# A change to a kernel

A Trainium2 kernel in Tile for eight cores. Each change is traced through the code before it is run; then its result is given, and at the end why.

## The reference

~~~python
import numpy as np
import jax
import jax.numpy as jnp
def _softmax(x, axis=-1):
    return jax.nn.softmax(x, axis=axis)
def _gelu(x):
    return jax.nn.gelu(x, approximate=True)
def _silu(x):
    return jax.nn.silu(x)
def _sigmoid(x):
    return jax.nn.sigmoid(x)
def _layernorm(x, axis=-1, eps=1e-05):
    m = jnp.mean(x, axis=axis, keepdims=True)
    v = jnp.var(x, axis=axis, keepdims=True)
    return (x - m) / jnp.sqrt(v + eps)
def _scatter_add(tgt, idx, src, axis=0):
    return tgt.at[idx].add(src)
def _segment_sum(src, seg, n):
    return jax.ops.segment_sum(src, seg, n)
kernel_name = 'mk_xattn_ffn_d1_seqx_r2_4f4bd9'
def setup_float32(seed: int=0):
    np.random.seed(seed)
    _w = jnp.asarray
    def _rec_inputs():
        import jax
        import jax.numpy as jnp
        _rk = jax.random.key(0)
        x = -0.000125 + 0.9999 * jax.random.normal(jax.random.fold_in(_rk, 1), (8, 512, 2048), jnp.float32)
        _lenS = 512 - jax.random.randint(jax.random.fold_in(_rk, 7), (8,), 0, max(1, 512 // 4) + 1, jnp.int32)
        _lenS2 = 512 - jax.random.randint(jax.random.fold_in(_rk, 8), (8,), 0, max(1, 512 // 4) + 1, jnp.int32)
        _ctx_4096P = jax.random.normal(jax.random.fold_in(_rk, 11), (8, 16, 2048), jnp.float32)
        _ctx_4096c = jax.random.dirichlet(jax.random.fold_in(_rk, 511), 0.3 * jnp.ones((16,), jnp.float32), (8, 512))
        _ctx_4096t = jnp.einsum('bsk,bkd->bsd', _ctx_4096c, _ctx_4096P)
        _ctx_4096t = _ctx_4096t * jax.lax.rsqrt(jnp.mean(jnp.square(_ctx_4096t)) + 1e-12) * 0.953939
        ctx_4096 = -1.52775e-05 + 0.999936 * (_ctx_4096t + 0.3 * jax.random.normal(jax.random.fold_in(_rk, 611), (8, 512, 2048), jnp.float32))
        return (x, ctx_4096)
    x, ctx_4096 = _rec_inputs()
    def _L0_xattn_setup():
        import jax, jax.numpy as jnp
        import numpy as np
        H = 8
        C = 2
        def _autocorrelation(Q, K, V):
            B, L, D = Q.shape
            d = D // H
            q = Q.reshape(B, L, H, d).transpose(0, 2, 1, 3)
            k = K.reshape(B, L, H, d).transpose(0, 2, 1, 3)
            v = V.reshape(B, L, H, d).transpose(0, 2, 1, 3)
            qf = jnp.fft.fft(q, axis=2)
            kf = jnp.fft.fft(k, axis=2)
            corr = jnp.fft.ifft(qf * jnp.conj(kf), axis=2).real
            topk = int(C * np.log(L))
            w, idx = jax.lax.top_k(corr.transpose(0, 1, 3, 2), topk)
            w = jax.nn.softmax(w, axis=-1)
            pos = jnp.arange(L)[:, None]
            out = jnp.zeros_like(v)
            for i in range(topk):
                g = jnp.minimum(idx[:, :, None, :, i] + pos, L - 1)
                out = out + w[:, :, None, :, i] * jnp.take_along_axis(v, g, axis=2)
            return out.transpose(0, 2, 1, 3).reshape(B, L, D)
        key = jax.random.key(0)
        k1, k2, k3 = jax.random.split(key, 3)
        B, L, D = (16, 256, 2048)
        Q = jax.random.normal(k1, (B, L, D), dtype=jnp.float32)
        K = jax.random.normal(k2, (B, L, D), dtype=jnp.float32)
        V = jax.random.normal(k3, (B, L, D), dtype=jnp.float32)
        return {'Q': Q, 'K': K, 'V': V}
    _L0_xattn_all = _L0_xattn_setup()
    _L0_xattn_in = {k: v for k, v in _L0_xattn_all.items() if k in ()}
    del _L0_xattn_all
    def _L0_ffn_setup():
        import jax, jax.numpy as jnp
        import numpy as np
        IN_F = 2048
        OUT_F = 2048
        RANK = 8
        NUM_EXPERTS = 64
        TOP_K = 16
        ROUTER_DIM = 16
        ALPHA = 32
        SCALING = ALPHA / TOP_K
        BOTTLENECK = NUM_EXPERTS * RANK
        key = jax.random.key(0)
        ks = jax.random.split(key, 5)
        x = jax.random.normal(ks[0], (4, 2048, IN_F), dtype=jnp.float32)
        bound_a = float(np.sqrt(6.0 / IN_F))
        A_w = jax.random.uniform(ks[1], (BOTTLENECK, IN_F), jnp.float32, -bound_a, bound_a)
        B_w = jax.random.normal(ks[2], (OUT_F, BOTTLENECK), dtype=jnp.float32) * 0.02
        Wq_w = jax.random.normal(ks[3], (ROUTER_DIM, IN_F), dtype=jnp.float32) * 0.02
        keys = jax.random.normal(ks[4], (NUM_EXPERTS, ROUTER_DIM), dtype=jnp.float32) * 0.01
        return {'x': x, 'A_w': A_w, 'B_w': B_w, 'Wq_w': Wq_w, 'keys': keys}
    _L0_ffn_all = _L0_ffn_setup()
    _L0_ffn_in = {k: v for k, v in _L0_ffn_all.items() if k in ('A_w', 'B_w', 'Wq_w', 'keys')}
    del _L0_ffn_all
    return {'x': x, 'ctx_4096': ctx_4096, 'L0_ffn_A_w': _L0_ffn_in['A_w'], 'L0_ffn_B_w': _L0_ffn_in['B_w'], 'L0_ffn_Wq_w': _L0_ffn_in['Wq_w'], 'L0_ffn_keys': _L0_ffn_in['keys']}
def reference_float32(x, ctx_4096, L0_ffn_A_w, L0_ffn_B_w, L0_ffn_Wq_w, L0_ffn_keys):
    import jax
    import jax.numpy as jnp
    def _L0_xattn_ref(Q, K, V):
        import jax, jax.numpy as jnp
        import numpy as np
        H = 8
        C = 2
        def _autocorrelation(Q, K, V):
            B, L, D = Q.shape
            d = D // H
            q = Q.reshape(B, L, H, d).transpose(0, 2, 1, 3)
            k = K.reshape(B, L, H, d).transpose(0, 2, 1, 3)
            v = V.reshape(B, L, H, d).transpose(0, 2, 1, 3)
            qf = jnp.fft.fft(q, axis=2)
            kf = jnp.fft.fft(k, axis=2)
            corr = jnp.fft.ifft(qf * jnp.conj(kf), axis=2).real
            topk = int(C * np.log(L))
            w, idx = jax.lax.top_k(corr.transpose(0, 1, 3, 2), topk)
            w = jax.nn.softmax(w, axis=-1)
            pos = jnp.arange(L)[:, None]
            out = jnp.zeros_like(v)
            for i in range(topk):
                g = jnp.minimum(idx[:, :, None, :, i] + pos, L - 1)
                out = out + w[:, :, None, :, i] * jnp.take_along_axis(v, g, axis=2)
            return out.transpose(0, 2, 1, 3).reshape(B, L, D)
        return _autocorrelation(Q, K, V)
    def _L0_ffn_ref(x, A_w, B_w, Wq_w, keys):
        import jax, jax.numpy as jnp
        import numpy as np
        IN_F = 2048
        OUT_F = 2048
        RANK = 8
        NUM_EXPERTS = 64
        TOP_K = 16
        ROUTER_DIM = 16
        ALPHA = 32
        SCALING = ALPHA / TOP_K
        BOTTLENECK = NUM_EXPERTS * RANK
        q = jnp.einsum('bsd,rd->bsr', x, Wq_w)
        scores = jnp.einsum('bsr,er->bse', q, keys)
        top_vals, top_idx = jax.lax.top_k(scores, TOP_K)
        top_w = jax.nn.softmax(top_vals, axis=-1)
        gate = jnp.sum(jax.nn.one_hot(top_idx, NUM_EXPERTS, dtype=top_w.dtype) * top_w[..., None], axis=-2)
        z = jnp.einsum('bsd,nd->bsn', x, A_w)
        z = z.reshape(*z.shape[:-1], NUM_EXPERTS, RANK)
        z_gated = (z * gate[..., None]).reshape(*z.shape[:-2], BOTTLENECK)
        out = jnp.einsum('bsn,on->bso', z_gated, B_w) * SCALING
        return out
    x = x + _L0_xattn_ref(_layernorm(x, axis=-1), ctx_4096, ctx_4096)
    x = x + _L0_ffn_ref(_layernorm(x, axis=-1), L0_ffn_A_w, L0_ffn_B_w, L0_ffn_Wq_w, L0_ffn_keys)
    return x
_drawn_inputs = setup_float32
def setup_float32(seed=0):
    import zlib
    import numpy as np
    out = dict(_drawn_inputs(seed))
    spreads = {}
    factors = {}
    for name, (base, spread) in spreads.items():
        noise = np.random.default_rng([zlib.crc32(name.encode()), seed]).standard_normal(out[name].shape)
        drawn = base * np.exp(spread * noise) if base else spread * noise
        out[name] = jnp.asarray(drawn.astype(out[name].dtype))
    for name, factor in factors.items():
        out[name] = (out[name] * factor).astype(out[name].dtype)
    return out
def setup_inputs():
    return {k: jnp.asarray(v).astype(jnp.bfloat16) for k, v in setup_float32(0).items()}
def reference(**inputs):
    out = reference_float32(**{k: v.astype(jnp.float32) for k, v in inputs.items()})
    return jax.tree.map(lambda v: v.astype(jnp.bfloat16), out)
~~~

## The kernel

This version passes the check below.

~~~python
import contextlib
import ml_dtypes
import numpy as np
import concourse.bass as bass
import concourse.tile as tile
from concourse import mybir
from concourse.replica_groups import get_dma_mask_from_physical
from concourse.libnrt import PhysicalAddress, logical_to_physical_core_id
F32 = mybir.dt.float32
I32 = mybir.dt.int32
F16 = mybir.dt.float16
BF16 = mybir.dt.bfloat16
ACT = mybir.ActivationFunctionType
ALU = mybir.AluOpType
AX = mybir.AxisListType
N = 512
D = 2048
CH = ((0, 256), (512, 512), (1024, 512), (1536, 512), (256, 256))
NCH = len(CH)
RSC = 64.0
def input_shard_spec():
    return {
        "x": (("core_a", "core_b", "hbm"), None, None),
        "ctx_4096": (("core_a", "core_b", "hbm"), None, None),
    }
def _mats():
    j = np.arange(256)
    f = np.arange(256)
    th0 = 2 * np.pi * f / N
    fs = f.astype(np.float64)
    fs[0] = 256
    ths = 2 * np.pi * fs / N
    th1 = 2 * np.pi * (f + 0.5) / N
    fwd = np.stack(
        [
            np.cos(np.outer(j + 0.5, th0)),
            np.sin(np.outer(j + 0.5, ths)),
            np.cos(np.outer(j + 0.5, th1)),
            np.sin(np.outer(j + 0.5, th1)),
        ]
    )
    cn = -2 * fwd[2].sum(0)
    c0 = np.zeros(256)
    c0[0] = 512
    tau = np.concatenate([np.arange(255, -1, -1), np.arange(256, N)]) - 1.0
    ir = 2 * np.cos(np.outer(th0, tau))
    ir[0] = 1
    ii = -2 * np.sin(np.outer(ths, tau))
    ii[0] = -np.cos(np.pi * tau)
    ic = np.concatenate([ir, ii]) * 1024 / N
    u = 256.0 - np.arange(256)
    w = 32 / (2 * N)
    a1 = 2 * np.cos(np.outer(th0, u))
    a1[0] = 1
    a2 = -2 * np.sin(np.outer(th1, u))
    b1 = -2 * np.sin(np.outer(ths, u))
    b1[0] = 0
    b2 = 2 * np.cos(np.outer(th1, u))
    b1[:, 0] = 0
    b2[:, 0] = 0
    ny = np.cos(np.pi * u)
    fwd = fwd.reshape(4, 2, 128, 256).transpose(2, 0, 1, 3)
    ic = ic.reshape(4, 128, N).transpose(1, 0, 2)
    inv = np.stack([np.concatenate([a1, a2]), np.concatenate([b1, b2])]) * w
    inv = inv.reshape(2, 4, 128, 256).transpose(2, 0, 1, 3)
    rows = np.concatenate([c0, cn, ny * w])[None]
    eye = np.eye(128)
    sq = np.stack([eye, -eye], axis=1)
    sqb = np.stack([eye, eye[::-1]], axis=1)
    h = np.float16
    return (
        np.ascontiguousarray(fwd).astype(h),
        np.ascontiguousarray(ic).astype(h),
        np.ascontiguousarray(inv).astype(h),
        rows.astype(h),
        np.ascontiguousarray(sq).astype(h),
        np.ascontiguousarray(sqb).astype(ml_dtypes.bfloat16),
    )
def kernel(tc, ins, outs):
    nc = tc.nc
    x, ctx = ins["x"], ins["ctx_4096"]
    Aw, Bw, Wq, keys = (ins["L0_ffn_" + k] for k in ("A_w", "B_w", "Wq_w", "keys"))
    out = outs[0]
    V, S, T, G, Y_ = nc.vector, nc.scalar, nc.tensor, nc.gpsimd, nc.sync
    pid = Y_.partition_id()
    h_fwd, h_ic, h_inv, h_rows, h_sq, h_sqb = [nc.inline_tensor(m, name=f"cmat{i}") for i, m in enumerate(_mats())]
    with tc.sbuf_pool(name="cst", bufs=1) as cst:
        rows = cst.tile([1, 768], F16, name="rows")
        sq = cst.tile([128, 2, 128], F16, name="sq")
        sqb = cst.tile([128, 2, 128], BF16, name="sqb")
        x1 = cst.tile([128, 4, D], BF16, name="x1")
        RT = cst.tile([128, 16, 65], F16, name="RT")
        keysn = cst.tile([64, 16], BF16, name="keysn")
        keysT = cst.tile([16, 64], F16, name="keysT")
        st1 = cst.tile([128, 4, 4, 6], F32, name="st1")
        xT = cst.tile([128, 4, 16, 129], BF16, name="xT")
        avg = cst.tile([128, 128], F16, name="avg")
        am = cst.tile([128, 64], F16, name="am")
        mv1 = cst.tile([128, 4, 2], F32, name="mv1")
        mh = cst.tile([128, 4], F32, name="mh")
        rs1 = cst.tile([128, 4], F32, name="rs1")
        nb1 = cst.tile([128, 4], F32, name="nb1")
        Ib, Jb = sqb[:, 0], sqb[:, 1]
        phf = tc.sbuf_pool(name="phf", bufs=1, side="right")
        pf = phf.__enter__()
        ph1 = tc.sbuf_pool(name="ph1", bufs=1)
        p1 = ph1.__enter__()
        fwd = p1.tile([128, 4, 2, 256], F16, name="fwd")
        ic = p1.tile([128, 4, N], F16, name="ic")
        inv = p1.tile([128, 2, 4, 256], F16, name="inv")
        v511 = p1.tile([1, D], BF16, name="v511")
        cxt = []
        ci = cst.tile([128, 8], I32, name="ci")
        ci2 = cst.tile([128, 16], I32, name="ci2")
        xi = cst.tile([128, 2], I32, name="xi")
        G.iota(xi[:], pattern=[[-128, 2]], base=255, channel_multiplier=-1)
        G.iota(ci2[:], pattern=[[-1024, 2], [1, 8]], base=2032, channel_multiplier=-8)
        G.iota(ci[:], pattern=[[-512, 2], [1, 4]], base=1016, channel_multiplier=-4)
        def gather(dst, src, idx):
            G.indirect_dma_start(out=dst, out_offset=None, in_=src, in_offset=bass.IndirectOffsetOnAxis(ap=idx, axis=0))
        def load_ctx(c):
            c0, w = CH[c]
            t = pf.tile([128, 4, w], BF16, name="cx", bufs=2)
            src = ctx[0].rearrange("t (c w) -> (t c) w", w=w)
            idx, per = (ci, 4) if w == 512 else (ci2, 8)
            for a in range(2):
                n = 128 - a
                j = a * per + c0 // w
                gather(t[0:n, a], src, idx[0:n, j : j + 1])
            Y_.dma_start(out=t[127:128, 1], in_=ctx[0, 511:512, c0 : c0 + w])
            Y_.dma_start(out=t[:, 2:4], in_=ctx[0, 255:511, c0 : c0 + w].rearrange("(a p) c -> p a c", p=128))
            return t
        xmq = pf.tile([128, 2, D], BF16, name="xmq")
        Y_.dma_start(out=xmq[:, 0], in_=x[0, 256:384, :])
        Y_.dma_start(out=xmq[:, 1], in_=x[0, 384:512, :])
        gather(x1[:, 0], x[0], xi[:, 0:1])
        cxt.append(load_ctx(0))
        gather(x1[:, 1], x[0], xi[:, 1:2])
        Y_.dma_start(out=rows[:], in_=h_rows[:, :])
        Y_.dma_start(out=v511[:], in_=ctx[0, 511:512, :])
        Y_.dma_start(out=keysn[:], in_=keys[:, :])
        Y_.dma_start(out=sq[:], in_=h_sq[:, :, :])
        for o in range(2):
            Y_.dma_start(out=fwd[:, 2 * o : 2 * o + 2], in_=h_fwd[:, 2 * o : 2 * o + 2])
        cxt.append(load_ctx(1))
        Y_.dma_start(out=ic[:], in_=h_ic[:, :, :])
        Y_.dma_start(out=inv[:], in_=h_inv[:, :, :, :])
        Y_.dma_start(out=x1[0:1, 2], in_=x[0, 511:512, :])
        Y_.dma_start(out=x1[1:128, 2], in_=x[0, 256:383, :])
        Y_.dma_start(out=x1[:, 3], in_=x[0, 383:511, :])
        Y_.dma_start(out=sqb[:], in_=h_sqb[:, :, :])
        wqn = xT[0:16, 3]
        Y_.dma_start(out=wqn[:, :, 0:128], in_=Wq[:, :].rearrange("r (a b) -> r a b", b=128))
        G.memset(mh[:], -0.5)
        G.memset(avg[:], 1.0 / 64)
        G.memset(xT[:, 0, :, 128:129], 1.0)
        G.memset(RT[:, :, 64:65], 1.0)
        pp = tc.psum_pool(name="pp", bufs=1, reuse_waits="tile")
        ps = pp.__enter__()
        def dft(dst, tag, ring, part, src, cs, scale, corr=None):
            m = 2 * ring + part
            def step(f):
                p = ps.tile([128, cs.stop - cs.start], F32, name=tag, bufs=2)
                fs = slice(f * 128, (f + 1) * 128)
                last = corr is None or (ring == 0 and f == 1)
                for k in range(2):
                    T.matmul(p[:], fwd[:, m, k, fs], src[:, k], start=(k == 0), stop=(k == 1 and last))
                if not last:
                    T.matmul(p[:], rows[0:1, 256 * ring + f * 128 : 256 * ring + (f + 1) * 128], v511[0:1, cs], start=False, stop=True)
                S.activation(dst[:, f], p[:], ACT.Copy, scale=scale)
            return [lambda: step(0), lambda: step(1)]
        def half(eng, tag, dst, a, b, c, d, add):
            t = (pf if tag == "ptmp" else p1).tile([128, 2, dst.shape[-1]], F16, name=tag, bufs=2)
            eng.tensor_mul(dst, a, b)
            eng.tensor_mul(t[:], c, d)
            (eng.tensor_add if add else eng.tensor_sub)(dst, dst, t[:])
        def xq(s):
            return x1[:, s] if s < 2 else xmq[:, s - 2]
        kk, Ps, cko = {}, {}, {}
        def keo(c):
            w, t = CH[c][1], cxt[c]
            ke = pf.tile([128, 2, w], F16, name="ke", bufs=2)
            ko = pf.tile([128, 2, w], F16, name="ko", bufs=2)
            E = V if c == 1 else G
            E.tensor_add(ke[:], t[:, 2:4], t[:, 0:2])
            E.tensor_sub(ko[:], t[:, 2:4], t[:, 0:2])
            cko[c] = ke, ko
        def kdft(c):
            c0, w = CH[c]
            cs = slice(c0, c0 + w)
            ke, ko = cko[c]
            kh = p1.tile([128, 9, w], F16, name="kh", bufs=3)
            Cp, Ck, Sk, Cn, Sn = kh[:, 0:3:2], kh[:, 1:3], kh[:, 3:5], kh[:, 5:7], kh[:, 7:9]
            kk[c] = Ck, Sk, Cp, Cn, Sn
            def fix():
                G.tensor_copy(kh[:, 0], kh[:, 1])
                G.tensor_copy(kh[0:1, 0], kh[0:1, 3])
                G.memset(kh[0:1, 3], 0.0)
            cc = dft(Ck, "mf", 0, 0, ke, cs, 1 / 32, corr=True)
            ss = dft(Sk, "mf", 0, 1, ko, cs, 1 / 32)
            s0 = ss[0]
            ss[0] = lambda: (s0(), fix())
            return cc + ss + dft(Cn, "mf", 1, 0, ke, cs, 1 / 32, corr=True) + dft(Sn, "mf", 1, 1, ko, cs, 1 / 32)
        def qpre(c):
            c0, w = CH[c]
            cs = slice(c0, c0 + w)
            qn = pf.tile([128, 4, w], F16, name="qn", bufs=1)
            for s in range(4):
                if c > 1 and s > 1:
                    S.activation(qn[:, s], xq(s)[:, cs], ACT.Identity, bias=nb1[:, s : s + 1], scale=rs1[:, s : s + 1])
                else:
                    V.tensor_scalar(qn[:, s], xq(s)[:, cs], rs1[:, s : s + 1], nb1[:, s : s + 1], ALU.mult, ALU.add)
            qe = pf.tile([128, 2, w], F16, name="qe", bufs=2)
            qo = pf.tile([128, 2, w], F16, name="qo", bufs=2)
            V.tensor_add(qe[:], qn[:, 2:4], qn[:, 0:2])
            ei = (V if c < 2 else G).tensor_sub(qo[:], qn[:, 2:4], qn[:, 0:2])
            qh = pf.tile([128, 2, 2, w], F16, name="qh", bufs=2)
            cko[c] = qe, qo, qh
            return ei
        def qdft(c):
            c0, w = CH[c]
            cs = slice(c0, c0 + w)
            qe, qo, qh = cko[c]
            return dft(qh[:, 0], "mf", 0, 0, qe, cs, 1 / 32) + dft(qh[:, 1], "mf", 0, 1, qo, cs, 1 / 32)
        def qprod(c):
            Ck, Sk, Cp, Cn, Sn = kk[c]
            qh = cko[c][2]
            P = p1.tile([128, 2, 2, CH[c][1]], F16, name="P", bufs=2)
            Ps[c] = P
            return [
                lambda: half(V, "ptmp", P[:, 0], qh[:, 0], Ck, qh[:, 1], Sk, True),
                lambda: half(V, "ptmp", P[:, 1], qh[:, 0], Sk, qh[:, 1], Cp, False),
            ]
        wts, tst = {}, {}
        def corr(c, i):
            cp = ps.tile([128, N], F32, name="cp", bufs=3)
            tst[c, i] = cp
            for k in range(4):
                T.matmul(cp[:], Ps[c][:, k // 2, k % 2, i * 128 : i * 128 + 128], ic[:, k], start=(k == 0), stop=(k == 3))
        def top(c, i):
            cp = tst[c, i]
            m16 = p1.tile([128, 16], F32, name="m16", bufs=3)
            scr = p1.tile([128, N], F32, name="scr", bufs=2)
            nb = p1.tile([128, 2], F32, name="sm", bufs=3)
            ew = p1.tile([128, N], F16, name="ew", bufs=3)
            V.max(m16[:, 0:8], cp[:])
            V.tensor_scalar(nb[:, 0:1], m16[:, 0:1], -1.0, None, ALU.mult)
            V.match_replace(scr[:], m16[:, 0:8], cp[:], -3.0e38)
            S.activation(ew[:], cp[:], ACT.Exp, bias=nb[:, 0:1])
            V.max(m16[:, 8:16], scr[:])
            tst[c, i] = cp, ew, m16, nb[:, 1:2]
        def maskw(c, i):
            cp, ew, m16, lz = tst[c, i]
            sg = p1.tile([128, N], F16, name="sg", bufs=3)
            dg = p1.tile([128, 2, 128], F16, name="dg", bufs=3)
            V.scalar_tensor_tensor(sg[:], cp[:], m16[:, 11:12], ew[:], ALU.is_ge, ALU.mult, accum_out=lz)
            V.reciprocal(lz, lz)
            S.activation(dg[:], sq[:], ACT.Copy, scale=lz)
            tst[c, i] = sg, dg
        def flip(c, i):
            sg, dg = tst[c, i]
            if i == 0:
                wts[c] = p1.tile([128, 4, CH[c][1]], F16, name="wt", bufs=2)
            wp = ps.tile([128, 4, 128], F32, name="wp", bufs=1)
            for o in range(2):
                for a in range(2):
                    M = sg[:, 256 + a * 128 : 384 + a * 128]
                    F = sg[:, a * 128 : a * 128 + 128]
                    T.matmul(wp[:, 2 * o + a], M, dg[:, 0], start=True, stop=False)
                    T.matmul(wp[:, 2 * o + a], F, dg[:, o], start=False, stop=True)
            S.activation(wts[c][:, :, i * 128 : i * 128 + 128], wp[:], ACT.Copy)
        bk = {}
        def wdft(c):
            c0, w = CH[c]
            cs = slice(c0, c0 + w)
            wt = wts[c]
            wh = p1.tile([128, 4, 2, w], F16, name="wh", bufs=2)
            bk[c] = wh
            r = []
            t2 = "mf" if c == NCH - 1 else "mb"
            for ring in (1, 0):
                r += dft(wh[:, 2 * ring], "mb", ring, 0, wt[:, 0:2], cs, 1.0)
                r += dft(wh[:, 2 * ring + 1], t2, ring, 1, wt[:, 2:4], cs, 1.0)
            return r
        def yprod(c):
            w = CH[c][1]
            Ck, Sk, Cp, Cn, Sn = kk[c]
            wh = bk[c]
            Y = p1.tile([128, 4, 2, w], F16, name="Y", bufs=2)
            bk[c] = Y
            zt = p1.tile([128, 2, w], F16, name="gtmp", bufs=2)
            return [
                lambda: G.tensor_mul(Y[:, 1], Cn, wh[:, 3]),
                lambda: half(V, "ytmp", Y[:, 3], Cn, wh[:, 2], Sn, wh[:, 3], True),
                lambda: G.tensor_mul(zt[:], Sn, wh[:, 2]),
                lambda: half(V, "ytmp", Y[:, 2], Cp, wh[:, 1], Sk, wh[:, 0], False),
                lambda: G.tensor_sub(Y[:, 1], Y[:, 1], zt[:]),
                lambda: half(V, "ytmp", Y[:, 0], Ck, wh[:, 0], Sk, wh[:, 1], True),
            ]
        def inverse(c):
            c0, w = CH[c]
            Y = bk[c]
            tab = p1.tile([128, 2, 2, w], F16, name="tab", bufs=2)
            bk[c] = tab
            def step(ab, i):
                isl = slice(i * 128, (i + 1) * 128)
                pa = ps.tile([128, w], F32, name="mb", bufs=2)
                if ab == 0:
                    T.matmul(pa[:], rows[0:1, 512 + i * 128 : 640 + i * 128], Y[0:1, 2, 0], start=True, stop=False)
                for k in range(4):
                    T.matmul(pa[:], inv[:, ab, k, isl], Y[:, 2 * ab + k // 2, k % 2], start=(k == 0 and ab == 1), stop=(k == 3))
                S.activation(tab[:, ab, i], pa[:], ACT.Copy)
            return [lambda ab=ab, i=i: step(ab, i) for ab in (1, 0) for i in range(2)]
        def finish(c):
            c0, w = CH[c]
            cs = slice(c0, c0 + w)
            tab = bk[c]
            ts = p1.tile([128, 2, w], F16, name="ts", bufs=1)
            if c == NCH - 1:
                with tc.high_priority():
                    V.tensor_add(ts[:, 0], tab[:, 0, 0], tab[:, 1, 0])
                    V.tensor_add(x1[:, 0, cs], x1[:, 0, cs], ts[:, 0])
                    turn(c, ((0,),))
                V.tensor_add(ts[:, 1], tab[:, 0, 1], tab[:, 1, 1])
            else:
                V.tensor_add(ts[:], tab[:, 0], tab[:, 1])
            V.tensor_sub(tab[:, 0], tab[:, 0], tab[:, 1])
            (V if c >= NCH - 2 else G).tensor_copy(tab[0:1, 0, 0], v511[0:1, cs])
            a = 1 if c == NCH - 1 else 0
            V.tensor_add(x1[:, a:2, cs], x1[:, a:2, cs], ts[:, a:2])
            rest = lambda: (G if c <= NCH - 2 else V).tensor_add(x1[:, 2:4, cs], x1[:, 2:4, cs], tab[:, 0])
            if c != NCH - 2:
                rest()
            return rest
        def turn(c, groups=((0, 1), (2, 3)), pool=None, tag="mf"):
            c0, w = CH[c]
            nk = w // 128
            for rr in groups:
                nr = len(rr)
                tp = (pool or ps).tile([128, nr, nk, 128], BF16, name=tag, bufs=2)
                for i, r in enumerate(rr):
                    for k in range(nk):
                        ch = c0 + k * 128
                        T.transpose(tp[:, i, k], x1[:, r, ch : ch + 128], Jb if r < 2 else Ib)
                S.copy(xT[:, rr[0] : rr[0] + nr, c0 // 128 : c0 // 128 + nk, 0:128], tp[:])
        late = [CH[-1][0] // 128 + i for i in range(CH[-1][1] // 128)]
        KO = [k for k in range(16) if k not in late] + late
        hd = {}
        def scores(r, ks):
            sp = hd[r][0]
            for k in ks:
                xk = xT[:, r, k, 0:128]
                if r != 2:
                    T.matmul(sp[:, 128:256], xk, xk, start=(k == KO[0]), stop=False)
                T.matmul(sp[:, 0:65], xk, RT[:, k], start=(r == 2 and k == KO[0]), stop=(k == KO[-1]))
        def zt(r, n):
            zp = hd[r][1]
            if r == 2:
                return hd[r][1 + n // 2][:, n % 2]
            return zp[:, n] if r > 0 or n < 3 else hd[r][2]
        def zs(r, ks, ns=range(4)):
            nt = 128 if r > 0 else 129
            whole = ks == KO or r == 2
            for n in ns:
                for k in ks:
                    T.matmul(
                        zt(r, n),
                        AT[:, k, n * 128 : (n + 1) * 128],
                        xT[:, r, k, 0:nt],
                        start=((whole or n in (0, 3)) and k == KO[0]),
                        stop=((whole or n >= 2) and k == KO[-1]),
                    )
        def centre():
            p = ps.tile([128, 64], F32, name="mf", bufs=2)
            for k in range(16):
                T.matmul(p[:], avg[:], RT[:, k, 0:64], start=(k == 0), stop=(k == 15))
            S.activation(am[:], p[:], ACT.Copy, scale=64.0 / D)
            G.tensor_sub(RT[:, :, 0:64], RT[:, :, 0:64], am[:].unsqueeze(1).to_broadcast([128, 16, 64]))
        with tc.high_priority():
            sq1 = cst.tile([128, 4], F32, name="sq1")
            def sums(src, mean, square):
                n = src.shape[-1]
                for f, scale, acc in ((ACT.Copy, 1.0 / n, mean), (ACT.Square, n**-0.5, square)):
                    jk = pf.tile([128, 4, 512], F16, name="qn", bufs=1)
                    jk = jk[:].rearrange("p a b -> p (a b)")[:, 0:n]
                    S.activation(jk, src, f, scale=scale, accum_out=acc)
            sums(xq(3), mv1[:, 3, 0:1], sq1[:, 3:4])
            sums(xq(1)[:, 1536:2048], sq1[:, 0:1], sq1[:, 1:2])
            G.memset(st1[:, 1, 3, 0:4:3], 256.0)
            for s, n in ((2, 4), (0, 4), (1, 3)):
                for g in range(n):
                    V.bn_stats(st1[:, s, g], xq(s)[:, g * 512 : (g + 1) * 512])
                if s == 1:
                    V.tensor_copy(st1[:, 1, 3, 1:6:3], sq1[:, 0:1].to_broadcast([128, 2]))
                    V.scalar_tensor_tensor(sq1[:, 1:2], sq1[:, 0:1], sq1[:, 0:1], sq1[:, 1:2], ALU.mult, ALU.subtract)
                    V.tensor_scalar(st1[:, 1, 3, 2:6:3], sq1[:, 1:2].to_broadcast([128, 2]), -256.0, None, ALU.mult)
                V.bn_aggr(mv1[:, s], st1[:, s])
            V.scalar_tensor_tensor(sq1[:, 2:3], mv1[:, 3, 0:1], mv1[:, 3, 0:1], sq1[:, 3:4], ALU.mult, ALU.subtract)
            V.tensor_scalar(mv1[:, 3, 1:2], sq1[:, 2:3], -1.0, None, ALU.mult)
            V.tensor_scalar(rs1[:], mv1[:, :, 1], 1e-5, None, ALU.add)
            powi = G.tensor_tensor(rs1[:], rs1[:], mh[:], op=ALU.pow)
            nbi = V.scalar_tensor_tensor(nb1[:], mv1[:, :, 0], -1.0, rs1[:], ALU.mult, ALU.mult)
        def run(steps):
            for f in steps:
                f()
        def span(steps, i, n):
            return steps[len(steps) * i // n : len(steps) * (i + 1) // n]
        def router_weights():
            kp = ps.tile([16, 64], BF16, name="mb", bufs=2)
            T.transpose(kp[:], keysn[:], Ib[0:64, 0:64])
            V.tensor_copy(keysT[:], kp[:])
            for g in range(2):
                rp = ps.tile([128, 8, 64], F32, name="mb", bufs=2)
                for k in range(8):
                    T.matmul(rp[:, k], wqn[:, g * 8 + k, 0:128], keysT[:], start=True, stop=True)
                S.activation(RT[:, g * 8 : g * 8 + 8, 0:64], rp[:], ACT.Copy, scale=RSC)
        def load_weights():
            phf.__exit__(None, None, None)
            phw = tc.sbuf_pool(name="phw", bufs=1, side="right", reuse_waits="tile")
            pw = phw.__enter__()
            AT = pw.tile([128, 16, N], BF16, name="AT")
            BT = pw.tile([128, 4, D], BF16, name="BT")
            Y_.dma_start_transpose(out=AT[:], in_=Aw[:, :])
            Y_.dma_start_transpose(out=BT[:], in_=Bw[:, :])
            return phw, AT, BT
        if True:
            keo(0)
            with tc.issue_after(powi.ins):
                run(kdft(0))
            qi = qpre(0)
            run(qdft(0))
            run(qprod(0))
            warm = ps.tile([128, 2, 128], F32, name="wp", bufs=1)
            for _ in range(70):
                T.matmul(warm[:], avg[:], avg[:].unsqueeze(1).to_broadcast([128, 2, 128]), start=True, stop=True)
            with tc.issue_after(qi.ins):
                keo(1)
            for c in range(NCH - 1):
                nt = CH[c][1] // 128
                nxt, prv = c + 1 < NCH, c > 0
                if c == 0:
                    corr(c, 0)
                ks = kdft(c + 1) if nxt else []
                ws = wdft(c - 1) if prv else []
                ys, qs, iv, qp = [], [], [], []
                for i in range(nt):
                    if i + 1 < nt:
                        corr(c, i + 1)
                    top(c, i)
                    if i == 0:
                        run(ws)
                        run(ks[:2])
                    if i == nt // 2 - 1:
                        run(ks[2:])
                        if prv:
                            ys = yprod(c - 1)
                            run(ys[:2])
                        if nxt:
                            qi = qpre(c + 1)
                            qs = qdft(c + 1)
                    if i == nt // 2:
                        run(qs)
                        run(ys[2:4])
                    if i > 0:
                        flip(c, i - 1)
                    if i == nt - 1:
                        run(ys[4:])
                        if nxt:
                            qp = qprod(c + 1)
                            run(qp[:1])
                        if prv:
                            iv = inverse(c - 1)
                            run(iv[:2])
                    maskw(c, i)
                run(qp[1:])
                run(iv[2:])
                flip(c, nt - 1)
                if nxt:
                    corr(c + 1, 0)
                if prv:
                    finish(c - 1)
                    turn(c - 1)
                if c == 0:
                    router_weights()
                if c + 2 < NCH:
                    with tc.issue_after((qi if c > 0 else powi).ins):
                        cxt.append(load_ctx(c + 2))
                        keo(c + 2)
                if c + 2 == NCH:
                    phw, AT, BT = load_weights()
            c = NCH - 1
            corr(c, 1)
            top(c, 0)
            ws = wdft(c - 1)
            run(ws[:4])
            top(c, 1)
            run(ws[4:])
            maskw(c, 0)
            maskw(c, 1)
            flip(c, 0)
            flip(c, 1)
            ys = yprod(c - 1)
            run(ys)
            iv = inverse(c - 1)
            ws = wdft(c)
            run(ws[:1] + iv[:1] + ws[1:4] + iv[1:2] + ws[4:])
            run(iv[2:])
            run(yprod(c))
            centre()
            rest = finish(c - 1)
            turn(c - 1, ((0,),))
            run(inverse(c))
            hd[0] = (
                ps.tile([128, 256], F32, name="cp", bufs=3),
                ps.tile([128, 3, 129], F32, name="cp", bufs=3),
                ps.tile([128, 129], F32, name="cp", bufs=3),
            )
            scores(0, KO[:14])
            zs(0, KO[:10])
            rest()
            finish(c)
            scores(0, KO[14:])
            hd[2] = [ps.tile([128, 256], F32, name="mb", bufs=2), ps.tile([128, 2, 128], F32, name="mb", bufs=2)]
        ph1.__exit__(None, None, None)
        with tc.sbuf_pool(name="ph2", bufs=1, reuse_waits="tile") as p2:
            quarters = [(0, 512), (512, 1024), (1024, 1536), (1536, 2048)]
            order = (0, 2, 1, 3)
            pieces = {r: quarters for r in order}
            pieces[0] = [(0, 256), (256, 512)] + quarters[1:]
            land = {(r, lo): p2.tile([128, 7, hi - lo], BF16, name=f"land{r}_{lo}") for r in order for lo, hi in pieces[r]}
            lands = [t[:] for t in land.values()]
            os = [p2.tile([128, D], BF16, name=f"o{r}") for r in range(4)]
            mv2 = p2.tile([128, 4, 5], F32, name="mv2")
            asum = p2.tile([128, 4], F32, name="asum")
            gates_of = {}
            queue, held = [], []
            def gates(r):
                sp = hd[r][0]
                sc = p2.tile([128, 3, 64], F32, name="scs", bufs=2)
                m8 = p2.tile([128, 20], F32, name="m8", bufs=2)
                jk = p2.tile([128, 128], F32, name="jk", bufs=1)
                sqs, nm, rr, r2, mu = (mv2[:, r, i : i + 1] for i in range(5))
                if r != 2:
                    V.tensor_tensor_reduce(jk[:], sp[:, 128:256], Ib, RSC * RSC / D, RSC * RSC * 1e-5, ALU.mult, ALU.add, sqs)
                else:
                    V.reduce_sum(sqs, pr[:], axis=AX.X)
                    V.tensor_scalar(sqs, sqs, RSC * RSC * 1e-5, None, ALU.add)
                V.tensor_scalar(nm, sp[:, 64:65], -RSC * RSC / D / D, None, ALU.mult)
                V.scalar_tensor_tensor(rr, sp[:, 64:65], nm, sqs, ALU.mult, ALU.add)
                G.tensor_tensor(rr, rr, mh[:, 0:1], op=ALU.pow)
                V.tensor_scalar(mu, sp[:, 64:65], -64.0 / D, None, ALU.mult)
                dmu = p2.tile([128, 128], F16, name="dmu", bufs=1)
                V.tensor_scalar(dmu[:], sq[:, 0], mu, None, ALU.mult)
                mp = ps.tile([128, 512], F32, name="wp", bufs=1)[:, 0:128]
                T.matmul(mp, avg[:], dmu[:], start=True, stop=True)
                V.max(m8[:, 0:8], sp[:, 0:64])
                V.tensor_scalar(sc[:, 0], sp[:, 0:64], m8[:, 0:1], None, ALU.subtract)
                V.match_replace(sc[:, 1], m8[:, 0:8], sp[:, 0:64], -3.0e38)
                m2i = V.max(m8[:, 8:16], sc[:, 1])
                ex = S.activation(sc[:, 2], sc[:, 0], ACT.Exp, scale=rr)
                mub = p2.tile([128, 128], F32, name="mub", bufs=2)
                with tc.issue_after(ex.ins):
                    S.copy(mub[:], mp)
                with tc.issue_after(m2i.ins):
                    V.tensor_scalar(r2, rr, 2.0 * RSC, None, ALU.mult)
                V.scalar_tensor_tensor(sc[:, 1], sp[:, 0:64], m8[:, 15:16], sc[:, 2], ALU.is_ge, ALU.mult, accum_out=m8[:, 17:18])
                V.reciprocal(m8[:, 18:19], m8[:, 17:18])
                ge = p2.tile([128, 64, 8], BF16, name="ge", bufs=2)
                gi = V.tensor_scalar(ge[:], sc[:, 1].unsqueeze(2).to_broadcast([128, 64, 8]), m8[:, 18:19], r2, ALU.mult, ALU.mult)
                gp = ps.tile([128, 512], F32, name="wp", bufs=1)[:].rearrange("p (n t) -> p n t", n=4)
                gef = ge[:].rearrange("p e r -> p (e r)")
                for n in range(4):
                    T.matmul(gp[:, n], gef[:, n * 128 : (n + 1) * 128], Ib, start=True, stop=True)
                gates_of[r] = mub, gp, gi.ins
            def ffn(r, between):
                mub, gp, gi = gates_of[r]
                zf = p2.tile([128, 4, 128], F32, name="zf", bufs=1)
                zg = p2.tile([128, 4, 128], BF16, name="zg", bufs=2)
                cut = 2 if r > 0 else 4
                for m in range(0, 4, cut):
                    for n in range(m, m + cut):
                        z = zt(r, n)
                        a = z[:, 128:129] if r == 0 else asum[:, n : n + 1]
                        with tc.issue_after(gi) if n > 0 else contextlib.nullcontext():
                            V.scalar_tensor_tensor(zf[:, n], mub[:], a, z[:, 0:128], ALU.mult, ALU.add)
                    for n in range(m, m + cut, 2):
                        zi = V.tensor_mul(zg[:, n : n + 2], zf[:, n : n + 2], gp[:, n : n + 2])
                if r == 0:
                    with tc.issue_after(zi.ins):
                        V.tensor_copy(asum[:, 0:3], hd[0][1][:, :, 128])
                        V.tensor_copy(asum[:, 3:4], hd[0][2][:, 128:129])
                o = os[r]
                for q in range(4):
                    cuts = [c for c in pieces[r] if c[0] // 512 == q]
                    for lo, hi in cuts:
                        early = q == 1 or (r == 0 and lo == 0)
                        po = ps.tile([128, hi - lo], F32, name="cp" if early else "mf", bufs=3 if early else 2)[:]
                        with tc.issue_after(pi.ins) if (r == 0 and 0 < lo <= 1024) or (r == 2 and lo == 512) else contextlib.nullcontext():
                            for n in range(4):
                                pi = T.matmul(po, zg[:, n], BT[:, n, lo:hi], start=(n == 0), stop=(n == 3 and r >= 2))
                        if r < 2:
                            pi = T.matmul(po, Jb, x1[:, r, lo:hi], start=False, stop=True)
                            S.copy(o[:, lo:hi], po)
                        else:
                            V.tensor_add(o[:, lo:hi], po, x1[:, r, lo:hi])
                        send(o[:, lo:hi], land[r, lo])
                        queue.append((o[:, lo:hi].unsqueeze(1), slice(0, 1), r, slice(lo, hi)))
                        held.append((land[r, lo][:], slice(1, 8), r, slice(lo, hi)))
                        if r > 0 or q >= 1:
                            n = 1 if r > 0 or q == 1 else 4
                            if r == 0 and q == 1:
                                queue[:0] = held[:1]
                            else:
                                queue.extend(held[:n])
                            del held[:n]
                        for st in queue:
                            store(*st)
                        queue.clear()
                    if q == 0:
                        q0i = pi
                    if q == 0 and r == 0:
                        with tc.issue_after(pi.ins):
                            scores(2, KO[10:])
                    if q == (2 if r == 2 else 1):
                        between(q0i.ins)
                    if q == 2 and r == 0:
                        hd[2].append(ps.tile([128, 2, 128], F32, name="cp", bufs=3))
                    if q == 2 and r == 0:
                        with tc.issue_after(q0i.ins):
                            zs(2, KO[14:], (0,))
                            zs(2, KO, (1,))
                    if q == 3 and r == 0:
                        zs(2, KO, (2, 3))
                for st in held:
                    store(*st)
                held.clear()
            def store(src, ranks, r, cols):
                if r < 2:
                    parts = [(0, 128, 128 - 128 * r)]
                elif r == 3:
                    parts = [(0, 128, 383)]
                else:
                    parts = [(0, 1, 511), (1, 112, 256), (113, 15, 368)]
                for p0, n, t0 in parts:
                    Y_.dma_start(
                        out=out[ranks, t0 : t0 + n, cols].rearrange("b t c -> t b c"),
                        in_=src[p0 : p0 + n],
                        cond=(pid == 0),
                    )
            sent = [0]
            def send(src, dst):
                sem = cc.sems[sent[0]]
                for arm in tc.SwitchCoreId([mybir.EngineType.Pool], n=256):
                    rank = arm.logical % 8
                    l0 = arm.logical - rank
                    pas = [
                        PhysicalAddress.from_phys(logical_to_physical_core_id(l0 + k, arm.node_id_4), node_id=arm.node_id_4)
                        for k in range(8)
                    ]
                    pa = pas[0]
                    masks = [get_dma_mask_from_physical(p.phys, pa.phys) for p in pas]
                    if rank == 0:
                        if sent[0] == 0:
                            cc.wait_entry_barrier(synchronizes=lands)
                        cc.wait_inc(sem, sum(m.bit_count() for m in masks[1:]), acquire=[dst[:]])
                    else:
                        cc.remote_dma(
                            dst[:, rank - 1],
                            src,
                            remote_sem=sem,
                            pid=pa.pnc,
                            routing_id=pa.rid,
                            local_sem=cc.sems[len(lands)],
                            dma_engine_mask=masks[rank],
                        )
                        if sent[0] == len(lands) - 1:
                            cc.wait_inc(cc.sems[len(lands)], masks[rank].bit_count() * len(lands), acquire_for_writing=[t[:] for t in os])
                sent[0] += 1
            with tc.collective(replica_groups=[list(range(8))], shared_outs=lands, sems=len(lands) + 1) as cc:
                gates(0)
                zs(0, KO[10:])
                j2 = os[3][:, 0:512]
                pr = cst.tile([128, 4], F32, name="pr")
                for i in range(4):
                    S.activation(j2, x1[:, 2, i * 512 : (i + 1) * 512], ACT.Square, scale=RSC / D**0.5, accum_out=pr[:, i : i + 1])
                turn(NCH - 2, ((2, 3), (1,)))
                turn(NCH - 1, ((2,), (1,), (3,)))
                scores(2, KO[:10])
                zs(2, KO[:14], (0,))
                for r, nx in zip(order, order[1:] + (None,)):
                    if nx is None:
                        ffn(r, lambda q0i: None)
                        break
                    if nx != 2:
                        tag, n = ("cp", 3) if nx == 1 else ("mb", 2)
                        hd[nx] = (ps.tile([128, 256], F32, name=tag, bufs=n), ps.tile([128, 4, 128], F32, name=tag, bufs=n))
                    def between(q0i):
                        if nx != 2:
                            with tc.issue_after(q0i):
                                scores(nx, KO)
                        gates(nx)
                    ffn(r, between)
                    if r > 0:
                        zs(nx, KO)
        pp.__exit__(None, None, None)
        phw.__exit__(None, None, None)
~~~

## The check

Each version is built for the chip and then run in the instruction-level simulator with its race detector on. The run must end, and the outputs must be finite and agree with the reference within bounds. A version can fail by a data race, a semaphore race, a deadlock, NaN or inf, wrong values, a read of memory that it has not written, or a refusal by the build. The simulator fills memory that was never written with NaN and refuses most reads of bytes that still belong to an earlier tile. Tile gives a tile its slot at its first write; tiles of one tag take their slots in the order in which the code first writes them, while other ready work may be reordered; a deadlock over slots is found when the kernel is built.

## Change 1, to the kernel above

~~~diff
--- before.py
+++ after.py
@@ -595,14 +595,24 @@
                     for lo, hi in cuts:
                         early = q == 1 or (r == 0 and lo == 0)
                         po = ps.tile([128, hi - lo], F32, name="cp" if early else "mf", bufs=3 if early else 2)[:]
-                        with tc.issue_after(pi.ins) if (r == 0 and 0 < lo <= 1024) or (r == 2 and lo == 512) else contextlib.nullcontext():
-                            for n in range(4):
-                                pi = T.matmul(po, zg[:, n], BT[:, n, lo:hi], start=(n == 0), stop=(n == 3 and r >= 2))
-                        if r < 2:
-                            pi = T.matmul(po, Jb, x1[:, r, lo:hi], start=False, stop=True)
-                            S.copy(o[:, lo:hi], po)
+                        if r == 0 and q == 3:
+                            for h in (lo, lo + 256):
+                                ph = po[:, h - lo : h - lo + 256]
+                                for n in range(4):
+                                    T.matmul(ph, zg[:, n], BT[:, n, h : h + 256], start=(n == 0), stop=False)
+                                T.matmul(ph, Jb, x1[:, r, h : h + 256], start=False, stop=True)
+                                S.copy(o[:, h : h + 256], ph)
+                                if h == lo:
+                                    zs(2, KO, range(2, 4))
                         else:
-                            V.tensor_add(o[:, lo:hi], po, x1[:, r, lo:hi])
+                            with tc.issue_after(pi.ins) if (r == 0 and 0 < lo <= 1024) or (r == 2 and lo == 512) else contextlib.nullcontext():
+                                for n in range(4):
+                                    pi = T.matmul(po, zg[:, n], BT[:, n, lo:hi], start=(n == 0), stop=(n == 3 and r >= 2))
+                            if r < 2:
+                                pi = T.matmul(po, Jb, x1[:, r, lo:hi], start=False, stop=True)
+                                S.copy(o[:, lo:hi], po)
+                            else:
+                                V.tensor_add(o[:, lo:hi], po, x1[:, r, lo:hi])
                         send(o[:, lo:hi], land[r, lo])
                         queue.append((o[:, lo:hi].unsqueeze(1), slice(0, 1), r, slice(lo, hi)))
                         held.append((land[r, lo][:], slice(1, 8), r, slice(lo, hi)))
@@ -629,8 +639,6 @@
                         with tc.issue_after(q0i.ins):
                             zs(2, KO[14:], (0,))
                             zs(2, KO, (1,))
-                    if q == 3 and r == 0:
-                        zs(2, KO, (2, 3))
                 for st in held:
                     store(*st)
                 held.clear()
~~~

### Trace

1. The diff, hunk by hunk.
 - Hunk 1: for `r == 0 and q == 3`, the single 512-column output product becomes two 256-column halves `ph` of the same `po` (tag "mf", 2 slots, one 2 KiB bank). Each half has five matmuls and its own `S.copy` into `os[0]`. Between the halves stands `zs(2, KO, range(2, 4))`. All other pieces keep the old code, one indent deeper.
 - Hunk 2: the `zs(2, KO, (2, 3))` that stood after the stores of r = 0, q = 3 goes away.

2. Which trips take the new branch? `pieces[0]` is (0,256), (256,512), (512,1024), (1024,1536), (1536,2048). `cuts` for q = 3 holds only (1536,2048), so the branch runs once, with h = 1536 and h = 1792. `early` is False there, so `po` is a [128,512] F32 tile of tag "mf": 2048 bytes, one bank. `ph` is `po[:, 0:256]` and then `po[:, 256:512]`. The operand slices `BT[:, n, 1536:1792]`, `BT[:, n, 1792:2048]` and the matching `x1[:, 0, ...]` lie inside D = 2048. Together the halves cover the old range exactly. The r = 1, 2, 3 calls never enter.

3. Arithmetic of a half. Matmul n = 0 has `start=True`; n = 1, 2, 3 have `start=False, stop=False`; then `Jb` against `x1` has `stop=True`. That is the old r < 2 sum, since the old stop was `n == 3 and r >= 2`, False for r = 0. Each half is one complete group before its read.

4. Does the second half's `start=True` damage the first? The Trainium skill's PSUM page states that a first matmul clears the written-bits of the whole 2 KiB bank over the written quadrants, while data stay. At that moment the first half's group has received its last matmul, `T.matmul(ph, Jb, ...)`, so nothing adds to columns 0:256 again. The cleared bits cost nothing, and the data remain for the copy.

5. Can the second half's matmul hit the bank while ScalarE reads the first half? That would be a bank collision. In code order `S.copy(o[:, 1536:1792], ph)` precedes the h = 1792 matmuls, and both touch the one tile `po`. Tile orders any two engines' accesses to the same bank within one tensor, even at disjoint columns. So the second half waits on the first copy, which waits on the first half. This also prevents the second start from being scheduled into the middle of the first group.

6. The moved `zs`. With r = 2, `zt(2, n)` returns `hd[2][1 + n // 2][:, n % 2]`, so n = 2, 3 give `hd[2][2][:, 0]` and `[:, 1]`. `hd[2]` begins with two "mb" tiles; the third comes from `if q == 2 and r == 0: hd[2].append(...)`. That runs at the end of the q = 2 trip, before q = 3 begins, so index 2 exists. `range(2, 4)` is only iterated, and yields the same 2, 3.

7. Flags of that call: `whole` is True because `ks == KO`, so each n starts at `KO[0]` and stops at `KO[-1]`. Loops run n outside, k inside: 16 matmuls for n = 2, then 16 for n = 3. The start of n = 3 clears bits after the n = 2 group has closed. These 32 matmuls are in another tile, hence another bank, than `po`; standing between the two halves, they do not touch the halves' bits.

8. Operands of the moved call: `AT` comes from the transposing load in `load_weights()`. `xT[:, 2, k, 0:128]` is filled for columns 0-511 by the in-loop `turn(c - 1)` calls (c - 1 = 0, 1), for `NCH - 2` by `turn(NCH - 2, ((2, 3), (1,)))`, and for `NCH - 1` by `turn(NCH - 1, ((2,), ...))`. Chunk 2, (1024,512), is turned in the c = 3 trip. All precede `ffn(0)`, so the earlier position reads nothing unwritten.

9. Slots of "cp" (3). First writes in code order: the three `hd[0]` tiles, `po` for (0,256), `po` for (512,1024), then `hd[2][2]`. After that come the r = 2 `po` at q = 1 and the `hd[1]` tiles. Moving `zs` inside the q = 3 trip passes no other "cp" first write, because the q = 3 `po` is "mf". The sequence is unchanged.

10. Could PE block for ever at `zs`, holding back half two? `hd[2][2]` needs an earlier "cp" tile released. The `hd[0]` tiles are last read by `gates(0)`, by the `zf` products and by the `asum` copies. The two `po` tiles are last read by `S.copy`. Every one of those depends on work earlier than q = 3; none depends on half two. No cycle closes through "cp".

11. Slots of "mf" (2). The q = 3 `po` takes the slot of an earlier r = 0 "mf" `po`, whose copy depends on none of the new instructions. It now lives until the second copy, and that copy waits only on half two. The next "mf" first write is r = 2 at lo = 0, later in code. `wp` (1 slot) holds the gate product of r = 2 from `gates(2)` at q = 1; neither the halves nor `zs` use that tag.

12. The name `pi`. The new branch does not rebind it. Its later uses are `if q == 0: q0i = pi` and the `issue_after` contexts for lo up to 1024 at r = 0. In `ffn(2)` it is a fresh local, bound at lo = 0 before lo = 512 reads `pi.ins`. No stale or unbound use arises, and `q0i` is still the q = 0 matmul.

13. Does `send` see both copies? `send(o[:, lo:hi], land[r, lo])` reads columns 1536:2048 of `os[0]`, overlapping both writes. Tile's access tracking makes the remote DMA and the store wait for both. The number of sends, semaphore indices and `land` shapes are untouched: still one send for this piece, so every `cc.wait_inc` count is the same.

14. Legality: TensorE writes PSUM in F32; ScalarE reads PSUM at 1024-byte offsets and writes BF16 to SBUF. A 256-column matmul is under the 512 limit. No SBUF is added.

15. Weighing: no fault was found. The riskiest new access is the second half's `start=True` into the bank that the first `S.copy` still reads; Tile's same-bank ordering over the one tile `po` closes it, and the first group's `stop=True` matmul makes the bit clear harmless. The moved `zs` keeps its tile, order and operands. The forecast is that the version passes.

Verdict before the run: it passes the check (chance of passing: 92 in 100).

### Result

The version passed the check.

## Why change 1 passed

A near version gave wrong values:

~~~text
AssertionError: relative error 4.289508e-01 > 2e-2
assert 0.42895075396326393 < 0.02
~~~

From that version to this one:

~~~diff
--- before.py
+++ after.py
@@ -594,15 +594,24 @@
                     cuts = [c for c in pieces[r] if c[0] // 512 == q]
                     for lo, hi in cuts:
-                        by_add = r >= 2 or (r == 0 and q >= 2)
                         early = q == 1 or (r == 0 and lo == 0)
                         po = ps.tile([128, hi - lo], F32, name="cp" if early else "mf", bufs=3 if early else 2)[:]
-                        with tc.issue_after(pi.ins) if (r == 0 and 0 < lo <= 1024) or (r == 2 and lo == 512) else contextlib.nullcontext():
-                            for n in range(4):
-                                pi = T.matmul(po, zg[:, n], BT[:, n, lo:hi], start=(n == 0), stop=(n == 3 and by_add))
-                        if not by_add:
-                            pi = T.matmul(po, Jb, x1[:, r, lo:hi], start=False, stop=True)
-                            S.copy(o[:, lo:hi], po)
+                        if r == 0 and q == 3:
+                            for h in (lo, lo + 256):
+                                ph = po[:, h - lo : h - lo + 256]
+                                for n in range(4):
+                                    T.matmul(ph, zg[:, n], BT[:, n, h : h + 256], start=(n == 0), stop=False)
+                                T.matmul(ph, Jb, x1[:, r, h : h + 256], start=False, stop=True)
+                                S.copy(o[:, h : h + 256], ph)
+                                if h == lo:
+                                    zs(2, KO, range(2, 4))
                         else:
-                            V.tensor_add(o[:, lo:hi], po, x1[:, r, lo:hi])
+                            with tc.issue_after(pi.ins) if (r == 0 and 0 < lo <= 1024) or (r == 2 and lo == 512) else contextlib.nullcontext():
+                                for n in range(4):
+                                    pi = T.matmul(po, zg[:, n], BT[:, n, lo:hi], start=(n == 0), stop=(n == 3 and r >= 2))
+                            if r < 2:
+                                pi = T.matmul(po, Jb, x1[:, r, lo:hi], start=False, stop=True)
+                                S.copy(o[:, lo:hi], po)
+                            else:
+                                V.tensor_add(o[:, lo:hi], po, x1[:, r, lo:hi])
                         send(o[:, lo:hi], land[r, lo])
                         queue.append((o[:, lo:hi].unsqueeze(1), slice(0, 1), r, slice(lo, hi)))
@@ -631,6 +640,4 @@
                             zs(2, KO[14:], (0,))
                             zs(2, KO, (1,))
-                    if q == 3 and r == 0:
-                        zs(2, KO, (2, 3))
                 for st in held:
                     store(*st)
~~~

The place that could most easily break is the residual of row group 0. `gather(x1[:, 0], x[0], xi[:, 0:1])` uses an iota of base 255 with `channel_multiplier=-1`, so partition p of `x1[:, 0]` holds token 255 − p. The output wants ascending tokens: `turn` transposes with `Jb` for r < 2, and `store` writes 128 tokens from 128. The residual must therefore be reversed across partitions. In the passing version both halves do that with `T.matmul(ph, Jb, x1[:, r, h : h + 256], start=False, stop=True)` before `S.copy`, and the q = 2 piece does it in the `if r < 2:` branch.

The near version set `by_add = r >= 2 or (r == 0 and q >= 2)`. For r = 0 and columns 1024 to 2047 it took `V.tensor_add(o[:, lo:hi], po, x1[:, r, lo:hi])`, which adds partition p to partition p. Each affected token received the residual of its mirror, token 383 − t. Nothing is unordered or unwritten, so only the comparison fails, with `4.289508e-01 > 2e-2`. The wrong part is 128 of 512 tokens times 1024 of 2048 columns, one eighth of the output; if the error is a ratio of norms, independent residuals there give about 0.5, so 0.43 is of the expected size. The message names no place. The rule comes from the code: VectorE keeps lanes, the reversal is `Jb`.

The halves sharing a bank stay safe because group one has ended before group two's start clears bits, and Tile holds half two's matmuls behind ScalarE's copy of half one, since both touch the bank of `po`.

The trace in hindsight. Step 3 decided it: each half keeps the `Jb` product against `x1`, the old r < 2 sum. It did not say that `Jb` reverses the partitions, which is why the product matters.

Step 8 is false in "columns 0-511 by the in-loop `turn(c - 1)` calls (c - 1 = 0, 1)": those chunks are (0,256) and (512,512), so columns 0-255 and 512-1023. Columns 256-511 come from the `NCH - 1` turn. Coverage is still complete. Step 12's list of the uses of `pi` leaves out `with tc.issue_after(pi.ins):` around `scores(2, KO[10:])`; it runs at q = 0, before the new branch, so the conclusion holds.

The simulator pass agrees with steps 4, 5 and 10 on the shared bank and on slots; it settles nothing about a chip, which was not run.

To carry over. When a residual add moves between a TensorE product and a VectorE add, check in which token order its tile was loaded: a product with a reversal matrix cannot become a lane-by-lane add.
